# A change to a kernel

A Trainium2 kernel in Tile for eight cores. Each change is traced through the code before it is run; then its result is given, and at the end why.

## The inputs

From the reference program:

~~~python
kernel_name = 'mk_macaron_d2_jaxref_r8_62f761'
~~~

The reference program's inputs, by name, type and shape, before any split over the cores:

~~~text
L0_attn_x: bfloat16 [4, 512, 128]
L0_attn_qkv_w: bfloat16 [3072, 128]
L0_attn_out_w: bfloat16 [128, 1024]
L0_attn_bias_p: bfloat16 [16, 1, 1]
L0_attn_bias_a: bfloat16 [16, 1, 1]
L0_attn_rope_freqs: bfloat16 [32]
L0_ffn_gate_w: bfloat16 [32, 128]
L0_ffn_gate_b: bfloat16 [32]
L0_ffn_w1: bfloat16 [32, 129, 512]
L0_ffn_w2: bfloat16 [32, 513, 128]
L1_attn_Wq: bfloat16 [128, 128]
L1_attn_Wk: bfloat16 [128, 128]
L1_attn_Wv: bfloat16 [128, 128]
L1_attn_Wo: bfloat16 [128, 128]
L1_ffn_w_gate: bfloat16 [352, 128]
L1_ffn_w_up: bfloat16 [352, 128]
L1_ffn_w_down: bfloat16 [128, 352]
~~~

## The kernel

This version passes the check below.

~~~python
import numpy as np
import concourse.bass as bass
from concourse import mybir
BF = mybir.dt.bfloat16
F32 = mybir.dt.float32
FR = mybir.dt.float32r
F16 = mybir.dt.float16
I32 = mybir.dt.int32
A = mybir.AluOpType
AF = mybir.ActivationFunctionType
AX = mybir.AxisListType
G = [list(range(8))]
EPS = 1e-5
MAGIC = 1.5 * 2.0**22
RTIE = 1.0 + 2.0**-21
def input_shard_spec():
    e8 = ("core_a", "core_b", "hbm")
    return {
        "L0_attn_x": (("core_a", "core_b"), None, None),
        "L0_attn_out_w": (None, "hbm"),
        "L0_attn_bias_p": ("hbm", None, None),
        "L0_attn_bias_a": ("hbm", None, None),
        "L0_ffn_w1": (e8, None, None),
        "L0_ffn_w2": (e8, None, None),
        "L1_attn_Wq": (None, "hbm"),
        "L1_attn_Wk": (None, "hbm"),
        "L1_attn_Wv": (None, "hbm"),
        "L1_attn_Wo": ("hbm", None),
    }
def _consts():
    r8 = np.sqrt(np.float64(8.0))
    slopes = np.array([2.0 ** (-0.5 * (i + 1)) for i in range(16)])
    c = np.zeros((128, 516), np.float32)
    c[:, 0:128] = np.eye(128)
    k = np.arange(128)
    c[:, 128:256] = np.where(k[:, None] <= k[None, :], 0.0, -99840.0)
    c[:, 256] = np.where((k % 64) < 32, -1.0, 1.0)
    r = k % 32
    c[:, 257] = np.where((r >= 8) & (r < 16), -1.0, 0.0)
    c[:, 258] = np.where((r >= 16) & (r < 24), -1.0, 0.0)
    c[:, 259] = np.where(r == 28, -1.0, 0.0)
    c[:, 260:388] = (k[:, None] // 32 == k[None, :] // 32) & (r[:, None] < 8)
    c[:, 388:516] = k[:, None] // 32 == k[None, :] // 32
    q = np.zeros((2, 2, 2, 2, 128), np.float16)
    for half in range(2):
        for g in range(2):
            for i in range(4):
                s = slopes[half * 8 + g * 4 + i] * r8
                hi = np.float16(s)
                o = 32 * i + 24
                q[half, 0, 0, g, o] = hi
                q[half, 0, 0, g, o + 1] = np.float16((s - np.float64(hi)) * 1024.0)
                q[half, 0, 0, g, o + 2], q[half, 1, 0, g, o + 2] = np.float16(255.0 * s), -np.float16(s)
                q[half, 0, 1, g, o], q[half, 1, 1, g, o] = -255.0, 1.0
                q[half, 0, 1, g, o + 1], q[half, 1, 1, g, o + 1] = -255.0 / 1024.0, 1.0 / 1024.0
                q[half, 0, 1, g, o + 2 : o + 5] = 1.0
    p = np.ones((2, 512), np.float16)
    p[1] = np.arange(512)
    return c, q.reshape(2, 2, 512), p
def kernel(tc, ins, outs):
    nc = tc.nc
    out = outs[0]
    V, S, T, P = nc.vector, nc.scalar, nc.tensor, nc.gpsimd
    pid = nc.partition_id()
    half = pid % 2
    bat = pid // 2
    cnp, qnp, pnp = _consts()
    cst_d = nc.inline_tensor(cnp, name="cst_main")
    aug_d = nc.inline_tensor(qnp, name="cst_aug")
    augp_d = nc.inline_tensor(pnp, name="cst_pos")
    import contextlib
    with contextlib.ExitStack() as es:
        cp = es.enter_context(tc.sbuf_pool(name="const", bufs=1))
        wp = es.enter_context(tc.sbuf_pool(name="work", bufs=1))
        ps_sc = es.enter_context(tc.psum_pool(name="ps_sc", bufs=2))
        ps_acc = es.enter_context(tc.psum_pool(name="ps_acc", bufs=1))
        ps_mm = es.enter_context(tc.psum_pool(name="ps_mm", bufs=1))
        def ct(shape, dt, name):
            return cp.tile(shape, dt, name=name)
        mmc = [0]
        def mm_tile(name="mm", dt=F32, slot=None):
            if slot is None:
                slot = mmc[0] % 2
                mmc[0] += 1
            return ps_mm.tile([128, 512 if dt == F32 else 1024], dt, name=name, tag="mm%d" % slot)
        def act_tables(set_id, ap):
            S.add_instruction(
                mybir.InstLoadActFuncSet(
                    act_func_set_id=set_id, name=nc.get_next_instruction_name(),
                    ins=[S.lower_ap(ap)], outs=[S.lower_ap(ap)],
                )
            )
        ET = mybir.EngineType
        es.enter_context(tc.manual_schedule(engines={ET.PE, ET.Activation, ET.DVE, ET.Pool}))
        fillers = []
        def F(n=1):
            for _ in range(n):
                if fillers:
                    fillers.pop(0)()
        pos = ct([128, 512], F32, "pos")
        P.iota(pos[:], [[1, 512]], base=0, channel_multiplier=0, allow_small_or_imprecise_dtypes=True)
        dist = wp.tile([128, 896], F32, name="dist", tag="ee", bufs=3)
        P.iota(dist[:], [[1, 896]], base=-384, channel_multiplier=-1, allow_small_or_imprecise_dtypes=True)
        xb = ct([128, 4, 128], BF, "xb")
        nc.sync.dma_start(out=xb[:], in_=ins["L0_attn_x"][0].rearrange("(t p) d -> p t d", p=128))
        cst = ct([128, 516], F32, "cst")
        S.dma_start(out=cst[:], in_=cst_d.ap())
        ident = cst[:, 0:128]
        gwb = ct([32, 128], BF, "gwb")
        nc.sync.dma_start(out=gwb[:], in_=ins["L0_ffn_gate_w"][:, :])
        w1 = ins["L0_ffn_w1"]
        w2 = ins["L0_ffn_w2"]
        w1sb = ct([128, 4, 512], BF, "w1sb")
        nc.sync.dma_start(out=w1sb[:], in_=w1[:, 0:128, :].rearrange("e d j -> d e j"))
        b1sb = ct([1, 4, 512], BF, "b1sb")
        nc.sync.dma_start(out=b1sb[:], in_=w1[:, 128:129, :].rearrange("e o j -> o e j"))
        w2sb = ct([128, 4, 4, 128], BF, "w2sb")
        for e in range(4):
            nc.sync.dma_start(out=w2sb[:, e], in_=w2[e, 0:512, :].rearrange("(c j) o -> j c o", j=128))
        b2sb = ct([1, 4, 128], BF, "b2sb")
        nc.sync.dma_start(out=b2sb[:], in_=w2[:, 512:513, :].rearrange("e o j -> o e j"))
        wqkv = ct([128, 3, 4, 128], BF, "wqkv")
        for j in range(3):
            P.dma_start(
                out=wqkv[:, j],
                in_=ins["L0_attn_qkv_w"][bass.ds(half * 512 + j * 1024, 512), :].rearrange("(t p) d -> p t d", p=128),
            )
        owb = ct([128, 4, 128], BF, "owb")
        nc.sync.dma_start(out=owb[:], in_=ins["L0_attn_out_w"][:, :].rearrange("d (t f) -> d t f", f=128))
        pa = ct([128, 2, 8], BF, "pa")
        for j, nm_ in enumerate(("L0_attn_bias_p", "L0_attn_bias_a")):
            src = ins[nm_][:, 0, 0]
            S.dma_start(out=pa[:, j, :], in_=bass.AP(tensor=src.tensor, offset=src.offset, ap=[[0, 128], [1, 8]]))
        frb = ct([128, 1], BF, "frb")
        for i in range(4):
            S.dma_start(out=frb[32 * i : 32 * i + 32, :], in_=ins["L0_attn_rope_freqs"][:].unsqueeze(1))
        augw = ct([2, 2, 2, 128], F16, "augw")
        P.dma_start(
            out=augw[:].rearrange("p j g c -> p (j g c)"), in_=aug_d.ap()[bass.ds(half, 1)].rearrange("a p c -> (a p) c")
        )
        augp = ct([2, 512], F16, "augp")
        nc.sync.dma_start(out=augp[:], in_=augp_d.ap())
        wq1 = ct([128, 2, 64], BF, "wq1")
        nc.sync.dma_start(out=wq1[:, 0, :], in_=ins["L1_attn_Wq"][:, :])
        nc.sync.dma_start(out=wq1[:, 1, :], in_=ins["L1_attn_Wk"][:, :])
        wv1 = ct([128, 64], BF, "wv1")
        nc.sync.dma_start(out=wv1[:], in_=ins["L1_attn_Wv"][:, :])
        wo1b = ct([128, 2, 128], BF, "wo1b")
        P.memset(wo1b[:], 0.0)
        wos = ins["L1_attn_Wo"][:, :]
        for i in range(4):
            for l in range(2):
                nc.sync.dma_start(
                    out=wo1b[32 * i + 8 * l : 32 * i + 8 * l + 8, :, :],
                    in_=wos.rearrange("(g i r) d -> i r g d", i=4, r=8)[i],
                )
        wgu = ct([88, 2, 4, 128], BF, "wgu")
        nc.sync.dma_start(out=wgu[:, 0], in_=ins["L1_ffn_w_gate"][:, :].rearrange("(t p) d -> p t d", p=88))
        nc.sync.dma_start(out=wgu[:, 1], in_=ins["L1_ffn_w_up"][:, :].rearrange("(t p) d -> p t d", p=88))
        wdb = ct([128, 352], BF, "wdb")
        nc.sync.dma_start(out=wdb[:], in_=ins["L1_ffn_w_down"][:, :])
        identb = ct([128, 128], BF, "identb")
        P.tensor_copy(identb[:], ident)
        epsc = ct([128, 1], F32, "epsc")
        V.memset(epsc[:], EPS)
        onesz = ct([1, 16], BF, "onesz")
        P.memset(onesz[:], 0.0)
        P.memset(onesz[:, 0:8], 1.0)
        ones8 = ct([1, 8], BF, "ones8")
        P.memset(ones8[:], 1.0)
        hg6 = ct([1, 1], F32, "hg6")
        V.memset(hg6[:], 0.0)
        act_tables(6, hg6[:])
        S.activation(dist[:], dist[:], AF.Abs)
        onesf = ct([128, 128], F32, "onesf")
        V.memset(onesf[:], 1.0)
        pac = ct([128, 3, 8], F32, "pac")
        frq = ct([128, 1], F32, "frq")
        cosT = ct([128, 512], F32, "cosT")
        sinT = ct([128, 512], F32, "sinT")
        Lt = wp.tile([128, 8, 896], F32, name="Lt", tag="lt")
        Et = wp.tile([128, 8, 512], F32, name="Et", tag="every")
        VH = ct([128, 4, 8, 128], FR, "VH")
        wT = ct([128, 3, 512], BF, "wT")
        wR = ct([128, 2, 512], BF, "wR")
        owT = ct([128, 4, 128], F32, "owT")
        ang = wp.tile([128, 512], F32, name="ang", tag="ta", bufs=2)
        nn = wp.tile([128, 512], F32, name="nn", tag="tb", bufs=2)
        RB = 1.5 * 2.0**23
        C1 = 6.28125
        C2 = float(2 * np.pi - C1)
        PI = 3.1415925
        ropes = [
            lambda: V.tensor_copy(frq[:], frb[:]),
            lambda: V.tensor_scalar(ang[:], pos[:], frq[:, 0:1], None, A.mult),
            lambda: V.tensor_scalar(nn[:], ang[:], float(1 / (2 * np.pi)), RB, A.mult, A.add),
            lambda: V.tensor_scalar(nn[:], nn[:], RB, None, A.subtract),
            lambda: V.scalar_tensor_tensor(ang[:], nn[:], -C1, ang[:], A.mult, A.add),
            lambda: V.scalar_tensor_tensor(ang[:], nn[:], -C2, ang[:], A.mult, A.add),
            lambda: V.tensor_scalar(nn[:], ang[:], float(np.pi / 2), float(-2 * np.pi), A.is_gt, A.mult),
            lambda: V.scalar_tensor_tensor(nn[:], ang[:], float(np.pi / 2), nn[:], A.add, A.add),
            lambda: V.tensor_scalar(ang[:], ang[:], PI, -PI, A.min, A.max),
            lambda: V.tensor_scalar(nn[:], nn[:], PI, -PI, A.min, A.max),
        ]
        def R(n):
            for _ in range(n):
                if ropes:
                    ropes.pop(0)()
        def sines():
            act_tables(9, hg6[:])
            S.activation(cosT[:], nn[:], AF.Sin)
            S.activation(sinT[:], ang[:], AF.Sin)
            P.tensor_scalar(sinT[:], sinT[:], cst[:, 256:257], None, A.mult)
            act_tables(10, hg6[:])
        def bias_tables(h0, h1):
            for h in range(h0, h1):
                S.activation(Lt[:, h, :], dist[:], AF.Ln, scale=pac[:, 1, h : h + 1], bias=1.0)
        def bias_factors():
            for h in range(8):
                S.activation(Et[:, h, :], Lt[:, h, 256:768], AF.Exp, scale=pac[:, 2, h : h + 1])
        def w_transposes(j):
            ps = ps_sc.tile([128, 2048], BF, name="wtp", tag="sc")
            for t in range(4):
                T.transpose(ps[:, t * 128 : t * 128 + 128], wqkv[:, j, t, :] if j < 3 else owb[:, t, :], identb[:])
            if j == 3:
                V.tensor_copy(owT[:].rearrange("p t d -> p (t d)"), ps[:, 0:512])
                return
            V.tensor_copy(wT[:, j, :], ps[:, 0:512])
            if j < 2:
                src = wT[:, j, :].rearrange("p (h two f) -> p h two f", two=2, f=32)
                dst = wR[:, j, :].rearrange("p (h two f) -> p h two f", two=2, f=32)
                P.tensor_copy(dst[:, :, 0, :], src[:, :, 1, :])
                P.tensor_copy(dst[:, :, 1, :], src[:, :, 0, :])
        gs = ct([128, 2], F32, "gs")
        g2 = ct([128, 2], F32, "g2")
        uns = ct([128, 1], F32, "uns")
        unsi = ct([128, 1], I32, "unsi")
        safe8 = ct([128, 1], F32, "safe8")
        def gram(j):
            gp = ps_sc.tile([128, 2, 512], F32, name="gram", tag="sc")[:, 0, :]
            for t in range(4):
                w_ = wT[:, j, t * 128 : t * 128 + 128]
                T.matmul(gp[:, t * 128 : t * 128 + 128], w_, w_, start=True, stop=True)
            gj = wp.tile([128, 512], F32, name="gj", tag="pt", bufs=4)
            S.activation(gj[:], gp, AF.Square, accum_out=gs[:, j : j + 1])
        def gram_flag():
            gp = ps_sc.tile([128, 2, 512], F32, name="gram", tag="sc")[:, 0, :]
            T.matmul(gp[:, 0:2], onesf[:], gs[:], start=True, stop=True)
            V.tensor_copy(g2[:], gp[:, 0:2])
            V.tensor_scalar(uns[:], g2[:, 0:1], g2[:, 1:2], float(30.0**4 / 2.0**16), A.mult, A.is_ge)
            V.tensor_copy(unsi[:], uns[:])
            V.tensor_scalar(safe8[:], uns[:], -0.125, 0.125, A.mult, A.add)
        def bias_params():
            V.tensor_scalar(pac[:, 0:2, :], pa[:], 0.01, None, A.max)
            V.tensor_scalar(pac[:, 2, :], pac[:, 0, :], -1.0, None, A.mult)
            V.tensor_scalar(pac[:, 0, :], pac[:, 0, :], -8.0, None, A.mult)
        x32 = ct([128, 4, 128], F32, "x32")
        V.tensor_copy(x32[:], xb[:])
        def layernorm(x, nt, xn):
            st = wp.tile([128, nt, 6], F32, name="lnst", tag="lnst")
            mv = wp.tile([128, nt, 2], F32, name="lnmv", tag="lnmv")
            for t in range(nt):
                V.bn_stats(st[:, t, :], x[:, t, :])
            for t in range(nt):
                V.bn_aggr(mv[:, t, :], st[:, t, :])
            rs = wp.tile([128, nt], F32, name="lnrs", tag="lnrs")
            S.activation(rs[:], mv[:, :, 1], AF.Ln, bias=epsc[:, 0:1])
            S.activation(rs[:], rs[:], AF.Exp, scale=-0.5)
            for t in range(nt):
                V.tensor_scalar(xn[:, t, :], x[:, t, :], mv[:, t, 0:1], rs[:, t : t + 1], A.subtract, A.mult)
        def transpose_split(xn, nt, xh, xl):
            ps = mm_tile("xT")
            for t in range(nt):
                T.transpose(ps[:, t * 128 : t * 128 + 128], xn[:, t, :], ident)
            S.copy(xh, ps[:, 0 : nt * 128])
            V.tensor_tensor(xl, ps[:, 0 : nt * 128], xh, A.subtract)
        def quant(x, nb, np_, dst, floor, tag):
            big = tag == "w"
            am = wp.tile([np_, nb], F32, name="qam", tag=tag + "am")
            V.tensor_reduce(am[:], x, AX.X, A.max, apply_absolute_value=True)
            sc = wp.tile([np_, nb], F32, name="qsc", tag=tag + "sc")
            V.tensor_scalar(sc[:], am[:], 1.0 / 6.0, floor, A.mult, A.max)
            rs = wp.tile([np_, nb], F32, name="qrs", tag=tag + "rs")
            V.tensor_scalar(rs[:], sc[:], RTIE, None, A.mult)
            V.reciprocal(rs[:], rs[:])
            xn = wp.tile([np_, nb, 16], F32, name="qxn", tag="qr0" if big else tag + "xn", bufs=2 if big else 1)
            V.tensor_tensor(xn[:], x, rs[:].unsqueeze(2).to_broadcast([np_, nb, 16]), A.mult)
            c = wp.tile([np_, nb, 16], F32, name="qc", tag="qr1" if big else tag + "c", bufs=2 if big else 1)
            V.tensor_scalar(c[:].bitcast(I32), xn[:].bitcast(I32), 0x7F800000, None, A.bitwise_and)
            V.tensor_scalar(c[:], c[:], 1.0, MAGIC, A.max, A.mult)
            V.tensor_tensor(xn[:], xn[:], c[:], A.add)
            V.tensor_tensor(xn[:], xn[:], c[:], A.subtract)
            V.tensor_tensor(dst, xn[:], sc[:].unsqueeze(2).to_broadcast([np_, nb, 16]), A.mult)
        gwT = ct([128, 64], BF, "gwT")
        def prep_gate():
            ps = mm_tile("gwps", BF)
            T.transpose(ps[:, 0:32], gwb[:], identb[0:32, 0:32])
            V.tensor_copy(gwT[:].rearrange("p (l e) -> p l e", l=2), ps[:, 0:32].unsqueeze(1).to_broadcast([128, 2, 32]))
        def moe(xn, xh, xl, idx):
            lg = mm_tile("lg")
            T.matmul(lg[0:64, :], gwT[:], xh, start=True, stop=False)
            T.matmul(lg[0:64, :], gwT[:], xl, start=False, stop=True)
            F()
            v8 = wp.tile([64, 8], F32, name="v8", tag="v8")
            V.max(v8[:], lg[0:64, :])
            nm = wp.tile([64, 1], F32, name="nm", tag="nm")
            V.tensor_scalar(nm[:], v8[:, 0:1], -1.0, None, A.mult)
            ex = wp.tile([64, 512], F32, name="ex", tag="ex")
            sm = wp.tile([64, 1], F32, name="sm", tag="sm")
            S.activation(ex[:], lg[0:64, :], AF.Exp, bias=nm[:, 0:1], accum_out=sm[:])
            mk = wp.tile([64, 512], F32, name="mk", tag="mk")
            V.tensor_scalar(mk[:], lg[0:64, :], v8[:, 7:8], None, A.is_ge)
            F()
            rs = wp.tile([64, 1], F32, name="mrs", tag="mrs")
            V.reciprocal(rs[:], sm[:])
            M = wp.tile([64, 512], F32, name="M", tag="M")
            V.scalar_tensor_tensor(M[:], ex[:], rs[:, 0:1], mk[:], A.mult, A.mult)
            mt = mm_tile("mt")
            for t in range(4):
                T.transpose(mt[:, t * 32 : t * 32 + 32], M[0:32, t * 128 : t * 128 + 128], ident[0:32, 0:32])
            MT = wp.tile([128, 4, 32], F32, name="MT", tag="MT")
            V.tensor_copy(MT[:].rearrange("p t e -> p (t e)"), mt[:, 0:128])
            F()
            mg = mm_tile("mg")
            for t in range(4):
                T.matmul(mg[:, 0:32], xn[:, t, :], MT[:, t, :], start=(t == 0), stop=(t == 3))
            F()
            ms = wp.tile([128, 8, 4], F32, name="ms", tag="ms")
            V.tensor_copy(ms[:].rearrange("p a b -> p (a b)"), mg[:, 0:32])
            mr = wp.tile([128, 8, 4], F32, name="mr", tag="mr")
            with tc.collective(replica_groups=G, shared_outs=[mr[:]], sems=1) as cc:
                inc = cc.remote_dma_broadcast_einops(mr[:], ms[:], remote_sem=cc.sems[0], rearrange="R P S F -> S P R F")
                F(2)
                hp = mm_tile("hp")
                for ec in range(16):
                    T.matmul(
                        hp[:, ec * 16 : ec * 16 + 16], b1sb[:, ec // 4, (ec % 4) * 128 : (ec % 4) * 128 + 128], onesz[:],
                        start=(ec == 0), stop=False, skip_group_check=True,
                    )
                cc.wait_inc(cc.sems[0], inc, acquire=[mr[:]])
            mhl = wp.tile([128, 4, 2, 8], F16, name="mhl", tag="mhl")
            mre = mr[:].rearrange("p r e -> p e r")
            V.tensor_copy(mhl[:, :, 0, :], mre)
            V.tensor_tensor(mhl[:, :, 1, :], mre, mhl[:, :, 0, :], A.subtract)
            for ec in range(16):
                e, c = ec // 4, ec % 4
                T.matmul(
                    hp[:, ec * 16 : ec * 16 + 16], w1sb[:, e, c * 128 : c * 128 + 128],
                    mhl[:, e].rearrange("p a b -> p (a b)"), start=False, stop=(ec == 15), skip_group_check=True,
                )
            hs = wp.tile([128, 16, 8], F32, name="hs", tag="hs")
            V.tensor_reduce(hs[:], hp[:, 0:256].rearrange("p (a l r) -> p a r l", l=2, r=8), AX.X, A.add)
            hg = wp.tile([128, 16, 8], F32, name="hg", tag="hg")
            S.activation(hg[:], hs[:], AF.Gelu)
            act_tables(6, hg6[0:1, 0:1])
            hh = wp.tile([128, 16, 2, 8], F16, name="hh", tag="hh")
            V.tensor_copy(hh[:, :, 0, :], hg[:])
            V.tensor_tensor(hh[:, :, 1, :], hg[:], hh[:, :, 0, :], A.subtract)
            op = mm_tile("op")
            T.matmul(op[0:16, :], onesz[:], b2sb[:].rearrange("o e d -> o (e d)"), start=True, stop=False, skip_group_check=True)
            for e in range(4):
                for c in range(4):
                    T.matmul(
                        op[0:16, e * 128 : e * 128 + 128], hh[:, e * 4 + c].rearrange("p l r -> p (l r)"), w2sb[:, e, c, :],
                        start=False, stop=(e == 3 and c == 3), skip_group_check=True,
                    )
            osb = wp.tile([16, 512], F32, name="osb", tag="mk")
            V.tensor_copy(osb[:], op[0:16, :])
            oall = wp.tile([64, 128], F32, name="oall", tag="oall")
            with tc.collective(replica_groups=G, shared_outs=[oall[:]], sems=1) as cc:
                inc = 0
                for l in range(2):
                    inc += cc.remote_dma_broadcast_einops(
                        oall[32 * l : 32 * l + 32, :], osb[8 * l : 8 * l + 8, :], remote_sem=cc.sems[0],
                        rearrange="R S (e d) -> S (R e) d", sizes={"e": 4},
                    )
                F(2)
                cc.wait_inc(cc.sems[0], inc, acquire=[oall[:]])
            return M, oall
        xn = ct([128, 4, 128], F32, "xn")
        xh = ct([128, 512], F16, "xh")
        xl = ct([128, 512], F16, "xl")
        layernorm(x32, 4, xn)
        bias_params()
        bias_tables(0, 2)
        R(1)
        prep_gate()
        transpose_split(xn, 4, xh[:], xl[:])
        wqp = ct([128, 2, 2, 128], BF, "wqp")
        wo1 = ct([128, 2, 128], F32, "wo1")
        maskb = ct([128, 128], BF, "maskb")
        grp8 = ct([128, 128], FR, "grp8")
        def attn1_weights():
            P.tensor_copy(maskb[:], cst[:, 128:256])
            P.tensor_copy(grp8[:], cst[:, 260:388])
            P.memset(wqp[:], 0.0)
            for j in range(2):
                for g in range(2):
                    for l in range(3):
                        P.tensor_copy(
                            wqp[:, j, g, :].rearrange("p (i f) -> p i f", f=32)[:, :, 8 * l : 8 * l + 8],
                            wq1[:, j, g * 32 : g * 32 + 32].rearrange("p (i f) -> p i f", f=8),
                        )
            P.tensor_copy(wo1[:], wo1b[:])
        def value_ones():
            for t in range(4):
                P.tensor_copy(VH[:, t, :, 64:128], onesf[:, 0:64].unsqueeze(1).to_broadcast([128, 8, 64]))
        fillers += [
            lambda: (bias_tables(2, 3), R(1)),
            lambda: (bias_tables(3, 4)),
            lambda: (bias_tables(4, 6), R(3)),
            lambda: (R(5)),
            lambda: (bias_tables(6, 8), sines(), value_ones()),
            lambda: (w_transposes(0), w_transposes(1)),
            lambda: (gram(0), gram(1), w_transposes(2)),
            lambda: (bias_factors(), gram_flag(), w_transposes(3)),
        ]
        M, oall = moe(xn, xh[:], xl[:], 0)
        yp = mm_tile("yp")
        for t in range(4):
            T.matmul(yp[:, t * 128 : t * 128 + 128], M[:, t * 128 : t * 128 + 128], oall[:], start=True, stop=True)
        xf = x32[:].rearrange("p t d -> p (t d)")
        V.scalar_tensor_tensor(xf, yp[:], 0.5, xf, A.mult, A.add)
        layernorm(x32, 4, xn)
        transpose_split(xn, 4, xh[:], xl[:])
        VL = wp.tile([128, 4, 8, 64], FR, name="VL", tag="vl8")
        def project_v(t):
            vp = mm_tile("vp", slot=1)
            T.matmul(vp[:], xh[:, t * 128 : t * 128 + 128], wT[:, 2, :], start=True, stop=False)
            T.matmul(vp[:], xl[:, t * 128 : t * 128 + 128], wT[:, 2, :], start=False, stop=True)
            vv = vp[:].rearrange("p (h f) -> p h f", f=64)
            S.copy(VH[:, t, :, 0:64], vv)
            V.tensor_tensor(VL[:, t], vv, VH[:, t, :, 0:64].bitcast(F32), A.subtract)
        oT = wp.tile([128, 4, 512], F32, name="oT", tag="big8")
        halves = {}
        def project(pr, j, a, slot=0):
            w_, tab = ((wT, cosT), (wR, sinT))[a]
            p_ = mm_tile("qa", slot=slot)
            T.matmul(p_[:], w_[:, j, pr * 128 : pr * 128 + 128], xh[:], start=True, stop=True)
            t_ = wp.tile([128, 512], F32, name="ta", tag="ta", bufs=2)
            V.tensor_tensor(t_[:], p_[:], tab[:], A.mult)
            if a == 0:
                halves[0] = t_
                return None
            qr = wp.tile([128, 512], FR, name="qr%d" % j, tag="qr%d" % j, bufs=2)
            P.tensor_tensor(qr[:], halves[0][:], t_[:], A.add)
            return qr
        def attn0(true_max):
            yps = []
            rots = {}
            mrows = {}
            scs = {}
            def row_max(pr):
                q_, k_ = rots[pr]
                if True:
                    mrow = wp.tile([1, 2, 512], F32, name="mrow", tag="rc")
                    mcol = wp.tile([128, 2, 4], F32, name="mcol", tag="mcol")
                    for i in range(2):
                        for t in range(4):
                            sc = ps_sc.tile([128, 2, 512], F32, name="scm", tag="sc")
                            T.matmul(
                                sc[:, 0, :], q_[64 * i : 64 * i + 64, t * 128 : t * 128 + 128], k_[64 * i : 64 * i + 64, :],
                                start=True, stop=True, tile_position=(64 * i, 0),
                            )
                            zz = wp.tile([128, 2, 512], F32, name="zm", tag="ee", bufs=3)
                            V.scalar_tensor_tensor(
                                zz[:, 0, :], Lt[:, 2 * pr + i, 384 - 128 * t : 896 - 128 * t], pac[:, 0, 2 * pr + i : 2 * pr + i + 1],
                                sc[:, 0, :], A.mult, A.add,
                            )
                            V.tensor_reduce(mcol[:, i, t : t + 1], zz[:, 0, :], AX.X, A.max, negate=True)
                            mp = mm_tile("mp", slot=0)
                            T.transpose(mp[0:1, 0:128], mcol[:, i, t : t + 1], ident)
                            V.tensor_copy(mrow[:, i, t * 128 : t * 128 + 128], mp[0:1, 0:128])
                mrows[pr] = mrow
            def scores(pr, kt):
                if kt == 0 and true_max:
                    row_max(pr)
                q_, k_ = rots[pr]
                sc = ps_sc.tile([128, 2, 512], F32, name="sc", tag="sc")
                for i in range(2):
                    T.matmul(
                        sc[:, i, :], k_[64 * i : 64 * i + 64, kt * 128 : kt * 128 + 128], q_[64 * i : 64 * i + 64, :],
                        start=True, stop=not true_max, tile_position=(64 * i, 0), skip_group_check=true_max,
                    )
                    if true_max:
                        T.matmul(sc[:, i, :], onesf[0:1, :], mrows[pr][:, i, :], start=False, stop=True, skip_group_check=True)
                scs[pr, kt] = sc
            def probs(pr, kt):
                sc = scs[pr, kt]
                zz = wp.tile([128, 2, 512], F32, name="zz", tag="ee", bufs=3)
                pt = wp.tile([128, 2, 512], FR, name="pt", tag="pt", bufs=4)
                if kt == 1 and not true_max:
                    S.activation(zz[:], sc[:], AF.Exp, scale=safe8[:, 0:1])
                    P.tensor_tensor(pt[:], zz[:], Et[:, 2 * pr : 2 * pr + 2, :], A.mult)
                else:
                    for i in range(2):
                        h = 2 * pr + i
                        V.scalar_tensor_tensor(
                            zz[:, i, :], Lt[:, h, 384 - 128 * kt : 896 - 128 * kt], pac[:, 0, h : h + 1], sc[:, i, :], A.mult, A.add
                        )
                    S.activation(pt[:], zz[:], AF.Exp, scale=0.125 if true_max else safe8[:, 0:1])
                return pt
            def values(pr, kt, pt, acc, first, last):
                for i in range(2):
                    h = 2 * pr + i
                    T.matmul(acc[:, i, :], VH[:, kt, h, :], pt[:, i, :], start=first, stop=False, skip_group_check=True)
                    T.matmul(acc[0:64, i, :], VL[:, kt, h, :], pt[:, i, :], start=False, stop=last, skip_group_check=True)
            rcs = {}
            def normalize(pr, acc):
                normalize_a(pr, acc)
                normalize_b(pr, acc)
            def normalize_a(pr, acc):
                rcs[pr] = rc = wp.tile([64, 2, 512], F32, name="rc", tag="rc")
                S.activation(rc[:], acc[64:128], AF.Ln)
                S.activation(rc[:], rc[:], AF.Exp, scale=-1.0)
            def normalize_b(pr, acc):
                rc = rcs[pr]
                for i in range(2):
                    V.tensor_tensor(oT[64 * i : 64 * i + 64, pr, :], acc[0:64, i, :], rc[:, i, :], A.mult)
            def out_proj(pr):
                if not yps:
                    yps.append(mm_tile("yo", slot=1))
                yp = yps[0]
                for t in range(4):
                    T.matmul(
                        yp[:, t * 128 : t * 128 + 128], oT[:, pr, t * 128 : t * 128 + 128], owT[:, pr, :],
                        start=(pr == 0 and t == 0), stop=(pr == 3), skip_group_check=True,
                    )
            rots[0] = [project(0, j, 0) or project(0, j, 1, 1) for j in range(2)]
            if true_max:
                units = [(pr, kt) for pr in range(4) for kt in range(4)]
                for pr in range(4):
                    acc = ps_acc.tile([128, 2, 512], F32, name="acc", tag="acc")
                    for kt in range(4):
                        scores(pr, kt)
                        values(pr, kt, probs(pr, kt), acc, kt == 0, kt == 3)
                    normalize(pr, acc)
                    out_proj(pr)
                    if pr < 3:
                        rots[pr + 1] = [project(pr + 1, j, 0) or project(pr + 1, j, 1) for j in range(2)]
            else:
                units = [(pr, kt) for pr in range(4) for kt in (1, 0, 2, 3)]
                parts = [(pr, j, a) for pr in range(1, 4) for j in range(2) for a in range(2)]
                def next_part():
                    if parts:
                        pr_, j_, a_ = parts.pop(0)
                        q_ = project(pr_, j_, a_)
                        if a_ == 1:
                            rots.setdefault(pr_, []).append(q_)
                scores(*units[0])
                scores(*units[1])
                pts = {}
                accs = {}
                for u in range(17):
                    pr = u // 4
                    if u < 16:
                        pts[u] = probs(*units[u])
                    if u % 4 == 2 and pr > 0:
                        normalize_b(pr - 1, accs[pr - 1])
                    if u < 16:
                        next_part()
                        if u < 2:
                            next_part()
                            project_v(2 * u)
                            project_v(2 * u + 1)
                        if u + 2 < 16:
                            scores(*units[u + 2])
                    w = u - 1
                    if w >= 0 and w % 4 > 0:
                        pw = w // 4
                        if w % 4 == 1:
                            accs[pw] = ps_acc.tile([128, 2, 512], F32, name="acc", tag="acc")
                        values(pw, units[w][1], pts[w], accs[pw], w % 4 == 1, w % 4 == 3)
                        if w % 4 == 2:
                            values(pw, 1, pts[4 * pw], accs[pw], False, False)
                    if u % 4 == 0 and 0 < u < 16:
                        normalize_a(pr - 1, accs[pr - 1])
                    if u % 4 == 3 and pr > 0:
                        out_proj(pr - 1)
                normalize(3, accs[3])
                out_proj(3)
            V.tensor_copy(ysb[:], yps[0][:])
        ysb = wp.tile([128, 512], F32, name="ysb", tag="ysb")
        attn0(False)
        flag = nc.values_load(unsi[0:1, 0:1], min_val=0, max_val=1)
        with tc.If(flag > 0):
            attn0(True)
        def add_full(every):
            V.tensor_tensor(xf, xf, every[:, bass.ds(bat * 2, 1), :].rearrange("p a f -> p (a f)"), A.add)
            V.tensor_tensor(xf, xf, every[:, bass.ds(bat * 2 + 1, 1), :].rearrange("p a f -> p (a f)"), A.add)
        def pair_sum(parts, dst_fn):
            every = wp.tile([128, 8, 512], F32, name="every", tag="every")
            with tc.collective(replica_groups=G, shared_outs=[every[:]], sems=1) as cc:
                inc = cc.remote_dma_broadcast_einops(every[:], parts, remote_sem=cc.sems[0], repeat="R p f -> S p R f")
                cc.wait_inc(cc.sems[0], inc, acquire=[every[:]])
            dst_fn(every)
        pair_sum(ysb[:], add_full)
        wguT = ct([128, 2, 352], F32, "wguT")
        wdT = ct([128, 3, 128], F32, "wdT")
        KI = (128, 128, 96)
        def prep_gate_up(j):
            wf = wp.tile([88, 4, 128], F32, name="wf", tag="ta", bufs=2)
            P.tensor_copy(wf[:], wgu[:, j])
            wqz = wp.tile([88, 4, 128], F32, name="wqz", tag="tb", bufs=2)
            quant(wf[:].rearrange("p t (b s) -> p (t b) s", s=16), 32, 88, wqz[:].rearrange("p t (b s) -> p (t b) s", s=16), 1e-12, "w")
            ps = ps_sc.tile([128, 2, 512], F32, name="wgp", tag="sc")[:, 0, :]
            for t in range(4):
                T.transpose(ps[:, t * 88 : t * 88 + 88], wqz[:, t, :], ident[0:88, 0:88])
            S.copy(wguT[:, j, :], ps[:, 0:352])
        def prep_down():
            wdf = wp.tile([128, 352], F32, name="wdf", tag="th")
            P.tensor_copy(wdf[:], wdb[:])
            wdq = wp.tile([128, 352], F32, name="wdq", tag="hq")
            quant(wdf[:].rearrange("p (b s) -> p b s", s=16), 22, 128, wdq[:].rearrange("p (b s) -> p b s", s=16), 1e-12, "h")
            ps = ps_sc.tile([128, 2, 512], F32, name="wdp", tag="sc")[:, 0, :]
            for t in range(3):
                T.transpose(ps[0 : KI[t], t * 128 : t * 128 + 128], wdq[:, t * 128 : t * 128 + KI[t]], ident)
            S.copy(wdT[:, 0:2, :].rearrange("p a b -> p (a b)"), ps[:, 0:256])
            S.copy(wdT[0:96, 2, :], ps[0:96, 256:384])
        l1b = wp.tile([128, 7168], FR, name="l1b", tag="lt")
        V1 = l1b[:, 0:4096].rearrange("p (t h f) -> p t h f", t=4, f=128)
        grp = l1b[:, 4096:4608].rearrange("p (i f) -> p i f", f=128)
        def attn1_pads():
            zr = wp.tile([128, 512], F32, name="zr", tag="ee", bufs=3)
            P.memset(zr[:], 0.0)
            for i in range(9):
                P.tensor_copy(l1b[:, 512 * i : 512 * i + 512], zr[:])
            for i in range(4):
                P.tensor_copy(grp[:, i, 32 * i : 32 * i + 32], onesf[:, 0:32])
        none = lambda: None
        fillers += [none, none, none, none, lambda: prep_gate_up(0), none, lambda: prep_gate_up(1), lambda: (prep_down(), attn1_weights(), attn1_pads())]
        layernorm(x32, 4, xn)
        transpose_split(xn, 4, xh[:], xl[:])
        M, oall = moe(xn, xh[:], xl[:], 1)
        xo = ct([128, 2, 128], F32, "xo")
        V.tensor_copy(xo[:], x32[:, bass.ds(half * 2, 2), :])
        Mo = ct([64, 256], F32, "Mo")
        V.tensor_copy(Mo[:], M[:, bass.ds(half * 256, 256)])
        yp = mm_tile("yp2")
        for t in range(2):
            T.matmul(yp[:, t * 128 : t * 128 + 128], Mo[:, t * 128 : t * 128 + 128], oall[:], start=True, stop=True)
        xof = xo[:].rearrange("p t d -> p (t d)")
        V.scalar_tensor_tensor(xof, yp[:, 0:256], 0.5, xof, A.mult, A.add)
        F(9)
        xno = ct([128, 2, 128], F32, "xno")
        def ffn():
            layernorm(xo, 2, xno)
            xq = wp.tile([128, 2, 128], F32, name="xq", tag="xq")
            quant(xno[:].rearrange("p t (b s) -> p (t b) s", s=16), 16, 128, xq[:].rearrange("p t (b s) -> p (t b) s", s=16), 1e-12, "x")
            xp = mm_tile("xqT")
            for t in range(2):
                T.transpose(xp[:, t * 128 : t * 128 + 128], xq[:, t, :], ident)
            xqT = wp.tile([128, 256], F32, name="xqTs", tag="xqTs")
            S.copy(xqT[:], xp[:, 0:256])
            yp = ps_acc.tile([128, 2, 512], F32, name="ffy", tag="acc")[:, 0, :]
            for t in range(2):
                gu = ps_sc.tile([128, 2, 512], F32, name="gu", tag="sc")
                for j in range(2):
                    T.matmul(gu[:, j, 0:352], xqT[:, t * 128 : t * 128 + 128], wguT[:, j, :], start=True, stop=True)
                th = wp.tile([128, 352], F32, name="th", tag="th")
                S.activation(th[:], gu[:, 0, 0:352], AF.Tanh, scale=0.5)
                h = wp.tile([128, 352], F32, name="h", tag="h")
                V.scalar_tensor_tensor(h[:], th[:], 1.0, gu[:, 0, 0:352], A.add, A.mult)
                V.tensor_tensor(h[:], h[:], gu[:, 1, 0:352], A.mult)
                hq = wp.tile([128, 352], F32, name="hq", tag="hq")
                quant(h[:].rearrange("p (b s) -> p b s", s=16), 22, 128, hq[:].rearrange("p (b s) -> p b s", s=16), 2e-12, "h")
                hp = mm_tile("hqT")
                for i in range(3):
                    T.transpose(hp[0 : KI[i], i * 128 : i * 128 + 128], hq[:, i * 128 : i * 128 + KI[i]], ident)
                hqT = wp.tile([128, 3, 128], F32, name="hqTs", tag="hqTs")
                S.copy(hqT[:, 0:2, :].rearrange("p a b -> p (a b)"), hp[:, 0:256])
                S.copy(hqT[0:96, 2, :], hp[0:96, 256:384])
                for i in range(3):
                    T.matmul(
                        yp[:, t * 128 : t * 128 + 128], hqT[0 : KI[i], i, :], wdT[0 : KI[i], i, :], start=(i == 0), stop=(i == 2)
                    )
                V.scalar_tensor_tensor(xo[:, t, :], yp[:, t * 128 : t * 128 + 128], 0.25, xo[:, t, :], A.mult, A.add)
        ffn()
        act_tables(6, hg6[:])
        layernorm(xo, 2, xno)
        xhl = ct([128, 2, 256], F16, "xhl")
        transpose_split(xno, 2, xhl[:, 0, :], xhl[:, 1, :])
        xall = wp.tile([128, 8, 512], F16, name="xall", tag="every")
        with tc.collective(replica_groups=G, shared_outs=[xall[:]], sems=1) as cc:
            inc = cc.remote_dma_broadcast_einops(
                xall[:], xhl[:].rearrange("p l f -> p (l f)"), remote_sem=cc.sems[0], repeat="R p f -> S p R f"
            )
            cc.wait_inc(cc.sems[0], inc, acquire=[xall[:]])
        for a in range(2):
            sl = xall[:, bass.ds(bat * 2 + a, 1), :].rearrange("p a f -> p (a f)")
            V.tensor_copy(xh[:, a * 256 : a * 256 + 256], sl[:, 0:256])
            P.tensor_copy(xl[:, a * 256 : a * 256 + 256], sl[:, 256:512])
        zsb = wp.tile([128, 512], F32, name="zsb", tag="ysb")
        yT = wp.tile([128, 2, 512], F32, name="yT", tag="vl8")
        qk1 = wp.tile([128, 2, 2, 512], FR, name="qk1", tag="big8")
        nmx = ct([128, 2, 2], F32, "nmx")
        for g in range(2):
            for j in range(2):
                pq = mm_tile("q1")
                T.matmul(pq[:], wqp[:, j, g, :], xh[:], start=True, stop=False)
                T.matmul(pq[:], wqp[:, j, g, :], xl[:], start=False, stop=False)
                T.matmul(pq[:], augw[:, j, g, :], augp[:], start=False, stop=True)
                hq_ = wp.tile([128, 512], FR, name="hq_", tag="ta", bufs=2)
                S.copy(hq_[:], pq[:])
                V.scalar_tensor_tensor(
                    qk1[:, g, j, :], hq_[:].bitcast(F32), cst[:, 257 + j : 258 + j], pq[:], A.mult, A.add
                )
                sq = wp.tile([128, 512], FR, name="sq", tag="tb", bufs=2)
                S.activation(sq[:], hq_[:].bitcast(F32), AF.Square)
                nr = ps_sc.tile([128, 2, 512], F32, name="nr", tag="sc")
                T.matmul(nr[:, 0, :], grp8[:], sq[:], start=True, stop=True)
                V.tensor_reduce(nmx[:, g, j : j + 1], nr[:, 0, :], AX.X, A.max)
        un1 = ct([128, 2], F32, "un1")
        V.tensor_tensor(un1[:], nmx[:, :, 0], nmx[:, :, 1], A.mult)
        V.tensor_scalar(un1[:], un1[:], 8.0 * 60.0**2, None, A.is_ge)
        fp_ = ps_sc.tile([128, 2, 512], F32, name="fp", tag="sc")
        T.matmul(fp_[:, 0, 0:2], onesf[:], un1[:], start=True, stop=True)
        vp = mm_tile("v1p")
        for t in range(4):
            T.matmul(vp[:, t * 64 : t * 64 + 64], xh[:, t * 128 : t * 128 + 128], wv1[:], start=True, stop=False)
            T.matmul(vp[:, t * 64 : t * 64 + 64], xl[:, t * 128 : t * 128 + 128], wv1[:], start=False, stop=True)
        un2 = ct([128, 1], F32, "un2")
        V.tensor_reduce(un2[:], fp_[:, 0, 0:2], AX.X, A.max)
        IR8 = float(1 / np.sqrt(8.0))
        safe1 = ct([128, 1], F32, "safe1")
        V.tensor_scalar(safe1[:], un2[:], 0.5, IR8, A.is_lt, A.mult)
        un1i = ct([128, 1], I32, "un1i")
        V.tensor_copy(un1i[:], un2[:])
        for g in range(2):
            def v1_slots(l):
                b_ = V1[:, 0, 4 * g, 8 * l : 8 * l + 8]
                return bass.AP(tensor=b_.tensor, offset=b_.offset, ap=[list(b_.ap[0]), [1024, 4], [160, 4], [1, 8]])
            vsrc = vp[:, 0:256].rearrange("p (t g i f) -> p t g i f", t=4, g=2, f=8)[:, :, g]
            S.copy(v1_slots(0), vsrc)
            V.tensor_tensor(v1_slots(1), vsrc, v1_slots(0).bitcast(F32), A.subtract)
        def attn1(scale):
            zp = mm_tile("z1", slot=1)
            units = [(g, kt, hp_) for g in range(2) for kt in range(4) for hp_ in range(2)]
            def scores(g, kt, hp_):
                q0 = kt * 128
                sc = ps_sc.tile([128, 2, 512], F32, name="sc1", tag="sc")
                for i2 in range(2):
                    i = hp_ * 2 + i2
                    T.matmul(
                        sc[:, i2, q0:512], qk1[32 * i : 32 * i + 32, g, 1, q0 : q0 + 128],
                        qk1[32 * i : 32 * i + 32, g, 0, q0:512], start=True, stop=False, tile_position=(32 * i, 0),
                        skip_group_check=True,
                    )
                for i2 in range(2):
                    T.matmul(sc[:, i2, q0 : q0 + 128], identb[:], maskb[:], start=False, stop=True, skip_group_check=True)
                return sc
            def values(aa, g, kt, hp_, p1):
                q0 = kt * 128
                for i2 in range(2):
                    i = hp_ * 2 + i2
                    for o, st in ((1, grp[:, i, :]), (0, V1[:, kt, g * 4 + i, :])):
                        T.matmul(
                            aa[:, o, q0:512], st, p1[:, i2, q0:512],
                            start=(kt == 0 and i == 0), stop=(kt == 3 and i == 3), skip_group_check=True,
                        )
            def normalize(g, aa):
                rc = wp.tile([128, 512], F32, name="rc1", tag="rc")
                S.activation(rc[:], aa[:, 1, :], AF.Ln)
                S.activation(rc[:], rc[:], AF.Exp, scale=-1.0)
                V.tensor_tensor(yT[:, g, :], aa[:, 0, :], rc[:], A.mult)
            def out_proj(g):
                for t in range(4):
                    T.matmul(
                        zp[:, t * 128 : t * 128 + 128], yT[:, g, t * 128 : t * 128 + 128], wo1[:, g, :],
                        start=(g == 0 and t == 0), stop=(g == 1), skip_group_check=True,
                    )
            sq_ = [scores(*units[0]), scores(*units[1])]
            prev = None
            for u, (g, kt, hp_) in enumerate(units):
                q0 = kt * 128
                sc = sq_.pop(0)
                p1 = wp.tile([128, 2, 512], FR, name="p1", tag="pt", bufs=4)
                S.activation(p1[:, :, q0:512], sc[:, :, q0:512], AF.Exp, scale=scale)
                if u + 2 < 16:
                    sq_.append(scores(*units[u + 2]))
                if prev is not None:
                    values(*prev)
                if u % 8 == 0:
                    if u:
                        normalize(0, aa)
                    aa = ps_acc.tile([128, 2, 512], F32, name="aa", tag="acc")
                if u == 11:
                    out_proj(0)
                prev = (aa, g, kt, hp_, p1)
            values(*prev)
            normalize(1, aa)
            out_proj(1)
            V.tensor_copy(zsb[:], zp[:])
        def subtract_max():
            mpad = wp.tile([128, 4, 128], F32, name="mpad", tag="ta", bufs=2)
            for g in range(2):
                V.memset(mpad[:], 0.0)
                for i in range(4):
                    for t in range(4):
                        n = t * 128 + 128
                        sc = ps_sc.tile([128, 2, 512], F32, name="scm", tag="sc")
                        T.matmul(
                            sc[:, 0, 0:n], qk1[32 * i : 32 * i + 32, g, 0, t * 128 : n], qk1[32 * i : 32 * i + 32, g, 1, 0:n],
                            start=True, stop=False, tile_position=(32 * i, 0), skip_group_check=True,
                        )
                        T.matmul(sc[:, 0, t * 128 : n], maskb[:], identb[:], start=False, stop=True, skip_group_check=True)
                        V.tensor_reduce(mpad[:, t, 32 * i + 27 : 32 * i + 28], sc[:, 0, 0:n], AX.X, A.max, negate=True)
                        V.tensor_copy(mpad[:, t, 32 * i + 28 : 32 * i + 29], mpad[:, t, 32 * i + 27 : 32 * i + 28])
                mp = mm_tile("mp", slot=0)
                for t in range(4):
                    T.transpose(mp[:, t * 128 : t * 128 + 128], mpad[:, t, :], ident)
                mh = wp.tile([128, 512], FR, name="mh", tag="tb", bufs=2)
                S.copy(mh[:], mp[:])
                ml = wp.tile([128, 512], FR, name="ml", tag="tb", bufs=2)
                V.scalar_tensor_tensor(ml[:], mh[:].bitcast(F32), cst[:, 259:260], mp[:], A.mult, A.add)
                V.tensor_tensor(qk1[:, g, 0, :], qk1[:, g, 0, :].bitcast(F32), ml[:].bitcast(F32), A.add)
        attn1(safe1[:, 0:1])
        flag1 = nc.values_load(un1i[0:1, 0:1], min_val=0, max_val=128)
        with tc.If(flag1 > 0):
            subtract_max()
            attn1(IR8)
        zo = wp.tile([128, 2, 128], F32, name="zo", tag="ex")
        zv = zsb[:].rearrange("p (t d) -> p t d", d=128)
        V.tensor_copy(zo[:], zv[:, bass.ds((1 - half) * 2, 2), :])
        every = wp.tile([128, 8, 256], F32, name="everyz", tag="every")
        with tc.collective(replica_groups=G, shared_outs=[every[:]], sems=1) as cc:
            inc = cc.remote_dma_broadcast_einops(
                every[:], zo[:].rearrange("p t d -> p (t d)"), remote_sem=cc.sems[0], repeat="R p f -> S p R f"
            )
            V.tensor_tensor(xo[:], xo[:], zv[:, bass.ds(half * 2, 2), :], A.add)
            cc.wait_inc(cc.sems[0], inc, acquire=[every[:]])
        V.tensor_tensor(xof, xof, every[:, bass.ds(bat * 2 + 1 - half, 1), :].rearrange("p a f -> p (a f)"), A.add)
        ffn()
        ob = ct([128, 256], BF, "ob")
        V.tensor_copy(ob[:], xof)
        oall_ = wp.tile([128, 8, 256], BF, name="oall_", tag="every")
        with tc.collective(replica_groups=G, shared_outs=[oall_[:]], sems=1) as cc:
            inc = cc.remote_dma_broadcast_einops(oall_[:], ob[:], remote_sem=cc.sems[0], repeat="R p f -> S p R f")
            cc.wait_inc(cc.sems[0], inc, acquire=[oall_[:]])
        for b in range(4):
            eng = nc.sync if b % 2 == 0 else nc.scalar
            eng.dma_start(
                out=out[b].rearrange("(t p) d -> p t d", p=128),
                in_=oall_[:, 2 * b : 2 * b + 2, :].rearrange("p a (t d) -> p (a t) d", d=128),
            )
~~~

## The check

Each version is built for the chip and then run in the instruction-level simulator with its race detector on. The run must end, and the outputs must be finite and agree with the reference within bounds. A version can fail by a data race, a semaphore race, a deadlock, NaN or inf, wrong values, a read of memory that it has not written, or a refusal by the build. The simulator fills memory that was never written with NaN and refuses most reads of bytes that still belong to an earlier tile. Tile gives a tile its slot at its first write; tiles of one tag take their slots in the order in which the code first writes them, while other ready work may be reordered; a deadlock over slots is found when the kernel is built.

## Change 1, to the kernel above

~~~diff
--- before.py
+++ after.py
@@ -433,18 +433,22 @@
             V.tensor_tensor(VL[:, t], vv, VH[:, t, :, 0:64].bitcast(F32), A.subtract)
         oT = wp.tile([128, 4, 512], F32, name="oT", tag="big8")
         halves = {}
-        def project(pr, j, a, slot=0):
-            w_, tab = ((wT, cosT), (wR, sinT))[a]
+        def project_mm(pr, j, a, slot=0):
             p_ = mm_tile("qa", slot=slot)
-            T.matmul(p_[:], w_[:, j, pr * 128 : pr * 128 + 128], xh[:], start=True, stop=True)
+            T.matmul(p_[:], (wT, wR)[a][:, j, pr * 128 : pr * 128 + 128], xh[:], start=True, stop=True)
+            return p_
+        def project_rot(p_, j, a):
             t_ = wp.tile([128, 512], F32, name="ta", tag="ta", bufs=2)
-            V.tensor_tensor(t_[:], p_[:], tab[:], A.mult)
+            V.tensor_tensor(t_[:], p_[:], (cosT, sinT)[a][:], A.mult)
             if a == 0:
                 halves[0] = t_
                 return None
             qr = wp.tile([128, 512], FR, name="qr%d" % j, tag="qr%d" % j, bufs=2)
             P.tensor_tensor(qr[:], halves[0][:], t_[:], A.add)
             return qr
+        def project(pr, j):
+            project_rot(project_mm(pr, j, 0), j, 0)
+            return project_rot(project_mm(pr, j, 1), j, 1)
         def attn0(true_max):
             yps = []
             rots = {}
@@ -526,7 +530,7 @@
                         yp[:, t * 128 : t * 128 + 128], oT[:, pr, t * 128 : t * 128 + 128], owT[:, pr, :],
                         start=(pr == 0 and t == 0), stop=(pr == 3), skip_group_check=True,
                     )
-            rots[0] = [project(0, j, 0) or project(0, j, 1, 1) for j in range(2)]
+            rots[0] = [project(0, j) for j in range(2)]
             if true_max:
                 units = [(pr, kt) for pr in range(4) for kt in range(4)]
                 for pr in range(4):
@@ -537,34 +541,45 @@
                     normalize(pr, acc)
                     out_proj(pr)
                     if pr < 3:
-                        rots[pr + 1] = [project(pr + 1, j, 0) or project(pr + 1, j, 1) for j in range(2)]
+                        rots[pr + 1] = [project(pr + 1, j) for j in range(2)]
             else:
                 units = [(pr, kt) for pr in range(4) for kt in (1, 0, 2, 3)]
                 parts = [(pr, j, a) for pr in range(1, 4) for j in range(2) for a in range(2)]
-                def next_part():
-                    if parts:
-                        pr_, j_, a_ = parts.pop(0)
-                        q_ = project(pr_, j_, a_)
+                pmm = {}
+                def part_mm(k):
+                    if k < 12:
+                        pmm[k] = project_mm(*parts[k])
+                def part_rot(k):
+                    if k < 12:
+                        pr_, j_, a_ = parts[k]
+                        q_ = project_rot(pmm[k], j_, a_)
                         if a_ == 1:
                             rots.setdefault(pr_, []).append(q_)
+                part_mm(0)
+                part_rot(0)
+                part_mm(1)
+                part_rot(1)
                 scores(*units[0])
                 scores(*units[1])
+                part_mm(2)
+                project_v(0)
                 pts = {}
                 accs = {}
                 for u in range(17):
                     pr = u // 4
                     if u < 16:
                         pts[u] = probs(*units[u])
-                    if u % 4 == 2 and pr > 0:
+                    part_rot(u + 2)
+                    if u % 4 == 1 and pr > 0:
                         normalize_b(pr - 1, accs[pr - 1])
-                    if u < 16:
-                        next_part()
-                        if u < 2:
-                            next_part()
-                            project_v(2 * u)
-                            project_v(2 * u + 1)
-                        if u + 2 < 16:
-                            scores(*units[u + 2])
+                    if u + 2 < 16:
+                        if u == 2:
+                            part_mm(u + 3)
+                        scores(*units[u + 2])
+                    if u != 2:
+                        part_mm(u + 3)
+                    if u < 3:
+                        project_v((2, 1, 3)[u])
                     w = u - 1
                     if w >= 0 and w % 4 > 0:
                         pw = w // 4
@@ -575,7 +590,7 @@
                             values(pw, 1, pts[4 * pw], accs[pw], False, False)
                     if u % 4 == 0 and 0 < u < 16:
                         normalize_a(pr - 1, accs[pr - 1])
-                    if u % 4 == 3 and pr > 0:
+                    if u % 4 == 2 and pr > 0:
                         out_proj(pr - 1)
                 normalize(3, accs[3])
                 out_proj(3)
~~~

### Trace

1. The diff, hunk by hunk.
   - `project` is split into `project_mm` (PE, PSUM tag mm0 or mm1) and `project_rot` (DVE multiply into tag "ta" with two buffers, Pool add into "qr0"/"qr1" with two buffers each). The new `project(pr, j)` chains both halves.
   - `rots[0]` now calls `project(0, j)`, so its second half moves from mm1 to mm0.
   - The true-max branch calls `project(pr + 1, j)`.
   - `next_part` becomes `part_mm(k)` and `part_rot(k)`, with the dictionary `pmm`. Parts 0 and 1 run before the scores; part 2's matmul and `project_v(0)` run before the loop.
   - In the loop, `part_rot(u + 2)` precedes `part_mm(u + 3)`. `project_v` runs in the order 0, 2, 1, 3.
   - `normalize_b` moves from u%4==2 to u%4==1, and `out_proj` from u%4==3 to u%4==2.

2. New names and operands. `project_mm(*parts[k])` unpacks (pr, j, a) into the first three parameters, and slot defaults to 0. `(wT, wR)[a][:, j, ...]` and `(cosT, sinT)[a][:]` select the same APs that `w_` and `tab` selected. PE still writes PSUM, DVE reads one PSUM input and one SBUF input, and Pool adds two SBUF tiles. Shapes stay [128, 512]. No operand changes its memory or dtype, and there is no new allocation under any tag.

3. Does any mm0 tile get overwritten before its rotation? The tag has one buffer, so it is enough that the written order alternates. Before the loop it is mm(0), rot(0), mm(1), rot(1), mm(2). At u=0: `part_rot(2)`, then `part_mm(3)`. At u=1: rot(3), then mm(4). At u=2: rot(4), then mm(5) through `if u == 2`, and the later `if u != 2` skips it, so part 5 is issued once. At u=3: rot(5), then mm(6). At u=8: rot(10), mm(11). At u=9: rot(11), and `part_mm(12)` is stopped by `if k < 12`. Each tile's only reader is written before the next tile's first write, so the slot's wait points backwards.

4. Moving `rots[0]`'s second half to mm0: `project` writes mm(a=0), rot(a=0), mm(a=1), rot(a=1). The second matmul waits for a DVE multiply already written. Explicit slots do not touch `mmc`, so later automatic slots keep their parity. This costs overlap only.

5. Are q and k complete when the scores want them? Part k for pr=1 is 0..3: (1,0,0), (1,0,1), (1,1,0), (1,1,1). rot(1) appends q before the loop and rot(3) appends k at u=1. The first use is `scores(*units[4])`, called at u=2, so `q_, k_ = rots[pr]` unpacks two entries. For pr=2, rot(5) falls at u=3 and rot(7) at u=5; `units[8]` is scored at u=6. For pr=3, rot(9) falls at u=7 and rot(11) at u=9; `units[12]` is scored at u=10. Each arrives one trip ahead, and q is always appended before k.

6. Does running rotations earlier overflow the two buffers of qr0 or qr1? Pair 0 and pair 1 fill both. Pair 2's qr0 is written at u=3 and takes pair 0's slot; pair 0's last reader is `scores(*units[3])`, written at u=1. Pair 2's qr1 is at u=5. Pair 3's qr0 at u=7 takes pair 1's slot, last read by `scores(*units[7])` at u=5; its qr1 comes at u=9. All releases lie behind.

7. `halves[0]` and "ta": rotations run strictly in k order, so each a=1 follows its a=0. A pair holds both "ta" buffers until `P.tensor_tensor(qr[:], halves[0][:], t_[:], A.add)`, and the next a=0 tile is first written after that add in code. Four manually ordered engines see no forward wait here.

8. Value projections: VH and VL are written for t=0 before the loop, 2 at u=0, 1 at u=1, 3 at u=2. Reads: u=2 has w=1, `units[1]` = (0,0), t=0. u=3 has w=2, `units[2]` = (0,2), t=2, plus `values(pw, 1, pts[4 * pw], ...)`, t=1. u=4 has w=3, t=3. Every row of VH and VL is written before its first read. All four use mm1 in turn, each read by `S.copy` and the DVE subtraction before the next.

9. mm1 against `yo`: `out_proj(0)` now first writes at u=6 rather than u=7. The last `project_v` is at u=2, so nothing else on mm1 intervenes until `V.tensor_copy(ysb[:], yps[0][:])`. The four `out_proj` calls stand at u=6, 10, 14 and after the loop. `start=(pr == 0 and t == 0)` remains the only bit clear in that bank, as the Trainium skill's PSUM page asks for groups sharing a bank at disjoint columns.

10. Does `normalize_b` now come before its reciprocal or before acc is finished? Pair 0: u=4 writes `values` with w=3 (last), then `normalize_a(0, ...)` writes rc on ScalarE. At u=5, `normalize_b(0, ...)` reads acc[0:64] and rc. At u=6 a new acc is taken at w=5, after that read; then `out_proj(0)` reads oT. For pair 2 the trips are 12, 13, 14. Pair 3 uses `normalize(3, accs[3])` after u=16, where w=15 closes the sum. The single "rc" buffer is written at u=4, 8, 12 and finally, always after its preceding `normalize_b`.

11. Score slots: tag "sc" has two buffers. `scores(*units[u + 2])` replaces scs[u], read by `probs(*units[u])` at the top of the same trip. At u=2 `part_mm(5)` sits ahead of these scores on PE and waits for rot(4) on DVE. rot(4) waits for mm(4), written at u=1, so no cycle forms. The last scores are `units[15]` at u=13.

12. "pt" has four buffers: pts[0] is last read at u=3, before pts[4] is written at u=4; pts[4] is last read at u=7, before pts[8] is written. The probs and values lines are unaltered, so the lifetimes hold.

13. The true-max branch calls project after `out_proj(pr)`, on mm0, with `yo` on mm1; `row_max` also uses mm0 and finishes its reads before the next pair is projected. Each pair's scores are all written before the projection two pairs on, so qr slots release in order.

14. Arithmetic: products, accumulation groups and the order of additions within each acc and `yo` remain. No semaphore or collective is altered. The cross-engine edges created by the moved reads are derived from the tile accesses.

15. Weighing: no fault emerged. The riskiest new access is the mm0 tile held across the trip boundary from `part_mm(u + 3)` to the next trip's `part_rot`; `part_rot(u + 2)` before either form of `part_mm(u + 3)` closes it. The earlier `normalize_b` is closed by `normalize_a` one trip before. The forecast is a pass.

Verdict before the run: it passes the check (chance of passing: 95 in 100).

### Result

The version passed the check.

## Why change 1 passed

A near version deadlocked:

~~~text
concourse.bass_interp.DeadlockException: Deadlock detected!
Tile qa_971 (needed by I-972, InstMatmult from kernel.py::438) is waiting for a slot of tag 'mm1' of pool 'ps_mm' (bufs=1); all of that tag's slots are held by yo_964.
If the tiles on a line above must be live at the same time, raise bufs= for their tag or give some of them another tag.
Core 0, ins I-976, InstTensorTensor from kernel.py::442 deadlocked waiting for instruction I-972, InstMatmult from kernel.py::438 to complete in instruction I-976
Core 0, ins I-978, InstTensorTensor from kernel.py::447 deadlocked waiting for instruction I-976, InstTensorTensor from kernel.py::442 to complete in instruction I-978
[cut]
~~~

From that version to this one:

~~~diff
--- before.py
+++ after.py
@@ -448,7 +448,6 @@
             return qr
         def project(pr, j):
-            ps = [project_mm(pr, j, a, a) for a in range(2)]
-            project_rot(ps[0], j, 0)
-            return project_rot(ps[1], j, 1)
+            project_rot(project_mm(pr, j, 0), j, 0)
+            return project_rot(project_mm(pr, j, 1), j, 1)
         def attn0(true_max):
             yps = []
~~~

The easiest place to break was `project`, which the true-max branch calls after `out_proj(pr)`. There `yps.append(mm_tile("yo", slot=1))` holds tag `mm1`, a single buffer, until `V.tensor_copy(ysb[:], yps[0][:])` at the end of `attn0`. The original code passed `slot=1` only for pair 0, before `yo` existed; its later call `project(pr + 1, j, 1)` kept the default slot 0.

The passing version keeps that property: `project_rot(project_mm(pr, j, 0), j, 0)` and the line after it never pass a slot, so both halves use `mm0` in turn, each multiplied out by the DVE before the next matmul writes.

The near version had `project_mm(pr, j, a, a)`, so the second half asked for `mm1`. Its message says `qa_971` waits for `mm1`, "held by yo_964". The branch that fits is the true-max one, since only there is `project` called after `out_proj(0)`: `yo` cannot be released before the later pairs' `out_proj`, and these need the very projection that waits. The rule is in the code and the message: one buffer per tag in `ps_mm`, here released after `yo`'s last reader. In the fast path `project` runs only before `yo`, and the parts use slot 0.

On a chip. No chip run of this version is shown, and a pass in the simulator leaves that open.

The trace in hindsight. Step 13 decided it: "on mm0, with `yo` on mm1" names the separation whose loss deadlocked the near version. Step 4 covers the first pair's move to `mm0`, and step 9 the fast path's use of `mm1`.

One loose step: step 5 says "Each arrives one trip ahead", which holds for k, and so for the complete pair, but not for q. Recounted, the second pair's k comes from rot(3) at u=1 and is scored at u=2, one trip; the third's from rot(7) at u=5, scored at u=6, one trip; the fourth's from rot(11) at u=9, scored at u=10. So k is one trip ahead, but q comes earlier: rot(1) before the loop, and rot(5) at u=3 and rot(9) at u=7, each three trips ahead. The order still holds.

The pass settles the slot doubts of steps 3, 6 and 11 for the build.

To carry over. When a helper's PSUM slot choice changes, check every caller, conditional arms included, for a call made while a long-lived accumulator holds that single-buffer tag and cannot be released until the helper's result is used.
